# A change to a kernel

A Trainium2 kernel in raw Bass. Each change is traced through the code before it is run; then its result is given, and at the end why.

## The inputs

From the reference program:

~~~python
kernel_name = 'mk_flamingo_gated_d1_seqx_r8_b9fb14'
~~~

The reference program's inputs, by name, type and shape:

~~~text
x: float32 [128, 64, 128]
ctx_1024: float32 [128, 64, 128]
fside_Bx1xSxS2_0: float32 [128, 1, 64, 64]
g_xattn: float32 [1]
g_ffn: float32 [1]
L0_xattn_Wq: float32 [1024, 128]
L0_xattn_Wk: float32 [1024, 128]
L0_xattn_Wv: float32 [1024, 128]
L0_xattn_Wo: float32 [128, 1024]
L0_ffn_Wg: float32 [128, 8]
L0_ffn_bg: float32 [8]
L0_ffn_W1: float32 [8, 128, 256]
L0_ffn_b1: float32 [8, 256]
L0_ffn_W2: float32 [8, 256, 128]
L0_ffn_b2: float32 [8, 128]
~~~

## The kernel

This version passes the check below. Parts that the changes do not touch are left out, as marked.

~~~python
from contextlib import ExitStack
import concourse.bass as bass
from concourse import mybir
F32 = mybir.dt.float32
F32R = mybir.dt.float32r
F16 = mybir.dt.float16
ALU = mybir.AluOpType
ACT = mybir.ActivationFunctionType
AX = mybir.AxisListType
B, S, D = 128, 64, 128
H, DV = 16, 64
E, HID = 8, 256
EPS = 1e-5
P = 128
N = 512
NBANK = 8
NSCORE = 2
TILES = B // 2
GT = N // P
GB = N // S
GROUPS = B // GB
FFN_LAG = 2 * GB
JG = H // 2
C = H * DV // P
BIAS_AT = 1
CL = 4
HC = HID // P
WS = 32.0
NX, NX2, NPB, NR = 4, 3, 3, 3
FIRST, LAST = -GB, B + FFN_LAG + GB + 3
POOL_HEADS = ((1, 3), (0, 1, 3), (0, 1, 3))
STAGED = [(g, h) for g in range(len(POOL_HEADS)) for h in range(H) if h % 4 in POOL_HEADS[g]]
TAIL = 114
def within(i, n):
    return 0 <= i < n
def three_passes(e, dst, lhs, rhs, start=True, stop=True):
    e.matmul(dst, lhs[0], rhs[0], start=start, stop=False, skip_group_check=True)
    e.matmul(dst, lhs[0], rhs[1], start=False, stop=False, skip_group_check=True)
    return e.matmul(dst, lhs[1], rhs[0], start=False, stop=stop, skip_group_check=True)
def flamingo_block(nc, x, ctx, mask, g_xattn, g_ffn, Wq, Wk, Wv, Wo, Wg, bg, W1, b1, W2, b2, out):
    stack = ExitStack()
    with stack:
        def sb(name, shape, dt=F32):
            return stack.enter_context(nc.sbuf_tensor(name, shape, dt))
        def sem(name):
            return stack.enter_context(nc.semaphore(name))
        ident = sb("ident", [P, P])
        tri = sb("tri", [P, E, E])
        aH, aL = (sb(f"a{p}", [P, H, D], F16) for p in "HL")
        wvH, wvL = (sb(f"wv{p}", [P, 2, C // CL, DV, CL], F16) for p in "HL")
        woH, woL = (sb(f"wo{p}", [P, C, D], F16) for p in "HL")
        w1H, w1L = (sb(f"w1{p}", [P, E, HID], F16) for p in "HL")
        w2H, w2L = (sb(f"w2{p}", [P, E, HC, D], F16) for p in "HL")
        wgH, wgL = (sb(f"wg{p}", [P, E], F16) for p in "HL")
        b1col = sb("b1col", [P, E, HC])
        b2H, b2L = (sb(f"b2{p}", [E, D], F16) for p in "HL")
        bgrow = sb("bgrow", [P, E])
        gates = sb("gates", [P, 2])
        tanh_gates = sb("tanh_gates", [P, 2])
        out_scale = sb("out_scale", [P, 2])
        x_raw = sb("x_raw", [P, NX, GT, D])
        ctx_raw = sb("ctx_raw", [P, 2, GT, D])
        mask_raw = sb("mask_raw", [P, 2, GB, S])
        stats = sb("stats", [P, 2, GT, 6])
        meanvar = sb("meanvar", [P, 2, GT, 2])
        rstd = sb("rstd", [P, 2, GT])
        minus_half = sb("minus_half", [P, GT])
        xhat = sb("xhat", [P, GT, D])
        x2hat = sb("x2hat", [P, GT, D])
        xtH, xtL = (sb(f"xt{p}", [P, 2, N], F16) for p in "HL")
        ctH, ctL = (sb(f"ct{p}", [P, 2, N], F16) for p in "HL")
        x2tH, x2tL = (sb(f"x2t{p}", [P, 2, N], F16) for p in "HL")
        qH, qL = (sb(f"q{p}", [P, 2, JG, GB, 2, S], F16) for p in "HL")
        x2 = sb("x2", [P, NX2, GT, D])
        prob = sb("prob", [P, NPB, JG, S])
        row_max = sb("row_max", [P, NPB, JG])
        row_sum = sb("row_sum", [P, NPB, JG])
        row_inv = sb("row_inv", [P, NPB, JG])
        pt = sb("pt", [P, 2, N])
        ptH, ptL = (sb(f"pt{p}", [P, 2, N], F16) for p in "HL")
        vH, vL = (sb(f"v{p}", [P, 2, C // CL, DV, CL], F16) for p in "HL")
        vdH, vdL = (sb(f"vd{p}", [P, 2, 2, C // CL, 2, DV, CL], F16) for p in "HL")
        otH, otL = (sb(f"ot{p}", [P, 2, C, 2, S], F16) for p in "HL")
        logit_t = sb("logit_t", [E, N])
        logit = sb("logit", [P, 2, GT, E])
        logit_max = sb("logit_max", [P, 2, GT])
        expo = sb("expo", [P, 2, GT, E])
        above = sb("above", [P, GT, E, E])
        same = sb("same", [P, GT, E, E])
        rank = sb("rank", [P, GT, E])
# ... lines 91 to 98 left out
        def as_f32(tensor, pattern):
            return tensor.rearrange(pattern).bitcast(F32)
# ... lines 101 to 109 left out
        w2_raw = [y_scaled[:, :, :, :].rearrange("p a t d -> p (a t d)"),
                  x2[:, 1:3, :, :].rearrange("p a t d -> p (a t d)")]
        flat_w1 = [w[:, :, :].rearrange("p e n -> p (e n)") for w in (w1H, w1L)]
        flat_w2 = [w[:, :, :, :].rearrange("p e c d -> p (e c d)") for w in (w2H, w2L)]
        bank = [stack.enter_context(nc.psum_tensor(f"bank{i}", [P, N], F32)) for i in range(NBANK)]
        s_load = {name: sem(f"loaded_{name}") for name in (
            "Wq", "Wk", "Wv", "Wo", "Wg", "b2", "b1", "W1a", "W1b", "W2a", "W2b", "bg", "g_xattn", "g_ffn")}
        s_x = [sem(f"loaded_x{i}") for i in range(NX)]
        s_ctx = [sem(f"loaded_ctx{i}") for i in range(2)]
        s_mask = sem("loaded_mask")
        s_place = [[sem(f"placed_v{buf}{g2}") for g2 in range(2)] for buf in range(2)]
        s_store = [sem(f"stored{i}") for i in range(2)]
        s_wpe, s_xT, s_ctxT, s_x2T = sem("weights_pe"), sem("xT"), sem("ctxT"), sem("x2T")
        s_q, s_v, s_scores, s_pt, s_pv, s_wo = (sem(n) for n in ("q", "v", "scores", "pt", "pv", "wo"))
        s_hid, s_y, s_logitT, s_logit, s_pickT, s_b2 = (
            sem(n) for n in ("hid", "y", "logitT", "logit", "pickedT", "b2out"))
        s_wact, s_xT_high, s_ctxT_high, s_x2T_high = (
            sem(n) for n in ("weights_high", "xT_high", "ctxT_high", "x2T_high"))
        s_q_high, s_v_high, s_exp, s_pt_high, s_pt_out, s_o_high = (
            sem(n) for n in ("q_high", "v_high", "exp", "pt_high", "pt_out", "o_high"))
        s_q_out = [sem(f"q_out{i}") for i in range(2)]
        s_relu = [sem(f"relu{c}") for c in range(HC)]
        s_hid_high = [sem(f"hid_high{c}") for c in range(HC)]
        s_b1col, s_tanh, s_logitT_out, s_gate_exp, s_pickT_high = (
            sem(n) for n in ("b1col", "tanh", "logitT_out", "gate_exp", "pickedT_high"))
        s_wdve, s_scale = sem("weights_low"), sem("out_scale")
        s_xT_low, s_ctxT_low, s_x2T_low = sem("xT_low"), sem("ctxT_low"), sem("x2T_low")
        s_q_low = [sem(f"q_low{i}") for i in range(2)]
        s_v_low, s_max, s_shift, s_sum, s_inv, s_o_low, s_res = (
            sem(n) for n in ("v_low", "max", "shift", "sum", "inverse", "o_low", "residual"))
        s_scaled, s_b2_add, s_y_tail, s_hid_tail = (sem(n) for n in ("y_scaled", "b2_add", "y_add_tail", "hid_low_tail"))
        s_marked, s_mask_in = sem("score_banks_marked"), sem("mask_in_bank")
        s_ln = [{k: sem(f"ln{w}_{k}") for k in ("stats", "aggr", "var", "rows")} for w in range(2)]
        s_logit_in, s_gt, s_eq, s_gmax, s_gshift = (sem(n) for n in ("logit_in", "gt", "eq", "gate_max", "gate_shift"))
        s_rank, s_picked, s_psum, s_pinv, s_comb1, s_comb, s_pickT_low = (
            sem(n) for n in ("rank", "picked", "picked_sum", "picked_inv", "comb1", "comb", "pickedT_low"))
        s_zero, s_ident, s_one, s_tri, s_half, s_vzero = (
            sem(n) for n in ("ident_zero", "ident", "tri_one", "tri", "minus_half", "v_zero"))
        s_rstd = [sem(f"rstd{w}") for w in range(2)]
        s_q_pool = [sem(f"q_low_pool{i}") for i in range(2)]
        s_pt_low, s_normal, s_y_add, s_before, s_above = (
            sem(n) for n in ("pt_low", "normal", "y_add", "rank_before", "rank_add"))
        s_hid_low = [sem(f"hid_low{c}") for c in range(HC)]
        q_low_at = {}
        for i in range(2):
            by_pool = by_dve = 0
            for g in range(GROUPS):
                for h in range(i, H, 2):
                    if (g, h) in STAGED:
                        by_pool += 1
                        q_low_at[g, h] = (s_q_pool[i], by_pool)
                    else:
                        by_dve += 1
                        q_low_at[g, h] = (s_q_low[i], by_dve)
        def q_out_at(g, h):
            return s_q_out[h % 2], sum(1 for k in STAGED if k[1] % 2 == h % 2 and k <= (g, h))
        def y_added(m):
            return (s_y_add, m + 1) if m < TAIL else (s_y_tail, m + 1 - TAIL)
        def hid_lowered(m, c):
            return (s_hid_tail, m + 1 - TAIL) if c == 1 and m >= TAIL else (s_hid_low[c], m + 1)
        def x_loaded(g):
            return s_x[g % NX], 16 * (g // NX + 1)
        def ctx_loaded(g):
            return s_ctx[g % 2], 16 * (g // 2 + 1)
        def placed(t, g2):
            return s_place[t % 2][g2], 64 * (t // 2 + 1)
        score_bank, turn = bank[:NSCORE], bank[NSCORE:]
        taken, bank_of = [], {}
        def bk(*name):
            return bank_of[name]
        def evicted(name):
            kind, *at = name
            if kind == "Q":
                g, h = at
                last = q_out_at(g, h) if (g, h) in STAGED else q_low_at[g, h]
                return [(s_q_high, g * H + h + 1), last]
            if kind == "V":
# ... lines 187 to 203 left out
        def take_bank(*name):
            bank_of[name] = turn[len(taken) % len(turn)]
            taken.append(name)
            return evicted(taken[-1 - len(turn)]) if len(taken) > len(turn) else []
        block = stack.enter_context(nc.Block())
        @block.tensor
        def _(pe):
            def transposes(name, g, src, after, count):
                for freed in take_bank(name, g):
                    pe.wait_ge(*freed)
                pe.wait_ge(*after)
                for t in range(GT):
                    last = pe.transpose(bk(name, g)[:, t * P:(t + 1) * P], src[:, t, :], ident[:, :])
                last.then_inc(count, 1)
            def queries(g, h):
                for freed in take_bank("Q", g, h):
                    pe.wait_ge(*freed)
                if h == 0:
                    pe.wait_ge(s_xT_low, g + 1)
                if g == 0 and h % 4 == 0:
                    pe.wait_ge(s_wdve, h // 4 + 1)
                three_passes(pe, bk("Q", g, h)[:, :], (aH[:, h, :], aL[:, h, :]),
                             (xtH[:, g % 2, :], xtL[:, g % 2, :])).then_inc(s_q, 1)
            def values(t, g2):
                g, i = t // GT, t % GT
                for freed in take_bank("V", t, g2):
                    pe.wait_ge(*freed)
                if i == 0:
                    pe.wait_ge(s_ctxT_low, g + 1)
                if t == 0:
                    pe.wait_ge(s_wdve, H // 4 + 2)
                three_passes(pe, bk("V", t, g2)[:, :], [c[:, g % 2, i * P:(i + 1) * P] for c in (ctH, ctL)],
                             [w[:, g2, :, :, :].rearrange("p a d c -> p (a d c)") for w in (wvH, wvL)]).then_inc(s_v, 1)
            def scores(b):
# ... lines 238 to 240 left out
                if i == 0:
                    pe.wait_ge(*q_low_at[g, H - 2])
                    pe.wait_ge(*q_low_at[g, H - 1])
                    pe.wait_ge(s_ctxT_low, g + 1)
                dst = score_bank[b % NSCORE]
                for jg in range(JG):
                    lhs = [q[:, g % 2, jg, i, :, :].rearrange("p a q -> p (a q)") for q in (qH, qL)]
                    last = three_passes(pe, dst[:, jg * S:(jg + 1) * S], lhs,
                                        (ctH[:, g % 2, cols], ctL[:, g % 2, cols]), start=False)
                last.then_inc(s_scores, 1)
            def transpose_probs(b):
                for freed in take_bank("PT", b):
                    pe.wait_ge(*freed)
                pe.wait_ge(s_normal, b + 1)
                p = prob[:, b % NPB, :, :].rearrange("p j k -> p (j k)")
                for j in range(4):
                    last = pe.transpose(bk("PT", b)[:, j * P:(j + 1) * P], p[:, j * P:(j + 1) * P], ident[:, :])
                last.then_inc(s_pt, 1)
            def probs_values(b):
                t = b // 2
                for freed in take_bank("PV", b):
                    pe.wait_ge(*freed)
                pe.wait_ge(s_pt_low, b + 1)
                pe.wait_ge(*placed(t, 0))
                pe.wait_ge(*placed(t, 1))
                for c in range(C):
                    cols = slice(c * S, (c + 1) * S)
                    lhs = [v[:, t % 2, b % 2, c // CL, :, :, c % CL].rearrange("p g d -> p (g d)") for v in (vdH, vdL)]
                    last = three_passes(pe, bk("PV", b)[:, cols], lhs, (ptH[:, b % 2, cols], ptL[:, b % 2, cols]))
                last.then_inc(s_pv, 1)
            def project_out(t):
                for freed in take_bank("Wo", t):
                    pe.wait_ge(*freed)
                if t == 0:
                    pe.wait_ge(s_wdve, H // 4 + 4)
                pe.wait_ge(s_o_low, 2 * t + 2)
                for c in range(C):
                    lhs = [o[:, t % 2, c, :, :].rearrange("p b q -> p (b q)") for o in (otH, otL)]
                    last = three_passes(pe, bk("Wo", t)[:, 0:D], lhs, (woH[:, c, :], woL[:, c, :]),
                                        start=(c == 0), stop=(c == C - 1))
                last.then_inc(s_wo, 1)
            def hidden(g, e, c):
                cols = slice(c * P, (c + 1) * P)
                for freed in take_bank("hid", g, e, c):
                    pe.wait_ge(*freed)
                if e == 0 and c == 0:
                    pe.wait_ge(s_x2T_low, g + 1)
                if g == 0 and e == 0 and c == 0:
                    pe.wait_ge(s_wdve, H // 4 + 8)
                three_passes(pe, bk("hid", g, e, c)[:, :], (w1H[:, e, cols], w1L[:, e, cols]),
                             (x2tH[:, g % 2, :], x2tL[:, g % 2, :])).then_inc(s_hid, 1)
# ... lines 292 to 331 left out
            pe.transpose(bk("b1T", 0)[:, 0:E * HC], b1_raw, ident[0:E * HC, 0:E * HC]).then_inc(s_wpe, 1)
            transposes("xT", 0, xhat, (s_ln[0]["rows"], 1), s_xT)
            for s in range(FIRST, LAST):
                g, i = s // GB, s % GB
                sooner = 2 if s < 0 else 0
                eg, ei = (s - FFN_LAG) // GB, (s - FFN_LAG) % GB
                hg, hi = (s - 1 - FFN_LAG) // GB, (s - 1 - FFN_LAG) % GB
# ... lines 339 to 358 left out
                if i == 6 and within(g + 2, GROUPS):
                    transposes("xT", g + 2, xhat, (s_ln[0]["rows"], g + 3), s_xT)
                if i == 6 - sooner and within(g + 1, GROUPS):
                    transposes("ctxT", g + 1, ctx_raw[:, (g + 1) % 2], ctx_loaded(g + 1), s_ctxT)
                if i == 6 and within(g - 1, GROUPS):
                    transposes("x2T", g - 1, x2hat, (s_ln[1]["rows"], g), s_x2T)
                if i == 7 and within(g - 1, GROUPS):
                    for freed in take_bank("logitT", g - 1):
# ... lines 367 to 395 left out
        def _(act):
            def queries_high(g, h):
                act.wait_ge(s_q, g * H + h + 1)
                if h == 0 and g >= 2:
                    act.wait_ge(s_scores, GB * (g - 1))
                if h == 0 and g == 0:
                    act.wait_ge(s_wdve, H // 4 + 6)
                    act.wait_ge(s_b1col, 1)
                j, h2, g2 = h // 4, h % 4 // 2, h % 2
                act.activation(qH[:, g % 2, 2 * j + g2, :, h2, :], bk("Q", g, h)[:, :].rearrange("p (b q) -> p b q", b=GB),
                               ACT.Copy).then_inc(s_q_high, 1)
            def queries_out(g, h):
                k = STAGED.index((g, h))
                act.wait_ge(s_q, g * H + h + 1)
                if k >= NR:
                    act.wait_ge(*q_low_at[STAGED[k - NR]])
                act.activation(hid[:, k % NR, :].rearrange("p (b q) -> p b q", b=GB),
                               bk("Q", g, h)[:, :].rearrange("p (b q) -> p b q", b=GB),
                               ACT.Copy).then_inc(s_q_out[h % 2], 1)
            def hidden_relu(g, e, c):
                m = g * E + e
                k = m * HC + c
                act.wait_ge(s_hid, k + 1)
                if k >= NR:
                    act.wait_ge(*hid_lowered((k - NR) // HC, (k - NR) % HC))
                else:
                    act.wait_ge(*q_low_at[STAGED[k - NR]])
                act.activation(hid[:, k % NR, :], bk("hid", g, e, c)[:, :], ACT.Relu,
                               bias=b1col[:, e, c:c + 1]).then_inc(s_relu[c], 1)
            def hidden_high(g, e, c):
                m = g * E + e
                act.wait_ge(s_hid, m * HC + c + 1)
                if m == 0:
                    act.wait_ge(s_wdve, H // 4 + 8)
                if m >= 2:
                    act.wait_ge(s_y, m - 1)
                act.activation(hidH[:, m % 2, c, :], bk("hid", g, e, c)[:, :], ACT.Relu,
                               bias=b1col[:, e, c:c + 1]).then_inc(s_hid_high[c], 1)
            def transposed_high(name, g, high, after, freed, count):
                act.wait_ge(after, g + 1)
                if freed is not None:
                    act.wait_ge(*freed)
                act.activation(high, bk(name, g)[:, :], ACT.Copy).then_inc(count, 1)
            def mask_into_bank(b):
                g, i = b // GB, b % GB
                if b == 0:
                    act.wait_ge(s_marked, 1)
                if i == 0:
                    act.wait_ge(s_mask, 32 * (g + 1))
                if b >= NSCORE:
                    act.wait_ge(s_shift, b - NSCORE + 1)
                act.activation(score_bank[b % NSCORE][:, :].rearrange("p (j k) -> p j k", j=JG),
                               mask_raw[:, g % 2, i, :].unsqueeze(1).to_broadcast([P, JG, S]),
                               ACT.Copy, scale=WS).then_inc(s_mask_in, 1)
            for n in range(H // 4):
                act.wait_ge(s_wpe, n + 1)
                act.activation(aH[:, 4 * n:4 * n + 4, :].rearrange("p h d -> p (h d)"), bk("weights", n)[:, :],
                               ACT.Copy, scale=WS).then_inc(s_wact, 1)
            for n in range(2):
                at = H // 4 + n
                act.wait_ge(s_wpe, at + 1)
                act.activation(wvH[:, :, n, :, :], bk("weights", at)[:, :].rearrange("p (c g d) -> p g d c", c=CL, g=2),
                               ACT.Copy, scale=WS).then_inc(s_wact, 1)
            for n in range(2):
                at = H // 4 + 2 + n
                act.wait_ge(s_wpe, at + 1)
                act.activation(woH[:, 4 * n:4 * n + 4, :], bk("weights", at)[:, :].rearrange("p (c d) -> p c d", c=4),
                               ACT.Copy, scale=WS).then_inc(s_wact, 1)
            act.wait_ge(s_wpe, H // 4 + 5)
            act.activation(b1col[:, :, :].rearrange("p e c -> p (e c)"), bk("b1T", 0)[:, 0:E * HC],
                           ACT.Copy, scale=WS).then_inc(s_b1col, 1)
            act.wait_ge(s_load["Wg"], 16)
            act.activation(wgH[:, :], wg_raw, ACT.Copy, scale=WS).then_inc(s_wact, 1)
            act.wait_ge(s_load["b2"], 16)
            act.activation(b2H[:, :], b2_raw, ACT.Copy, scale=WS).then_inc(s_wact, 1)
            transposed_high("xT", 0, xtH[:, 0, :], s_xT, None, s_xT_high)
            for s in range(FIRST, LAST):
                g, i = s // GB, s % GB
                sooner = 2 if s < 0 else 0
                eg, ei = (s - FFN_LAG) // GB, (s - FFN_LAG) % GB
                if within(g + 1, GROUPS):
# ... lines 477 to 484 left out
                if within(s - 1, B):
                    p = prob[:, (s - 1) % NPB, :, :]
                    act.wait_ge(s_shift, s)
                    act.activation(p, p, ACT.Exp, scale=1.0 / WS).then_inc(s_exp, 1)
                if within(s + 1, B):
                    mask_into_bank(s + 1)
# ... lines 491 to 496 left out
                    act.wait_ge(s_pt, b + 1)
                    if b >= 2:
                        act.wait_ge(s_pv, b - 1)
                    act.activation(ptH[:, b % 2, :], bk("PT", b)[:, :], ACT.Copy).then_inc(s_pt_high, 1)
                    if b >= 2:
                        act.wait_ge(s_pt_low, b - 1)
                    act.activation(pt[:, b % 2, :], bk("PT", b)[:, :], ACT.Copy).then_inc(s_pt_out, 1)
                if within(eg, GROUPS):
                    hidden_relu(eg, ei, 0)
                if within(s - 3, B):
                    b = s - 3
                    t = b // 2
                    act.wait_ge(s_pv, b + 1)
                    if t >= 2:
                        act.wait_ge(s_wo, t - 1)
                    act.activation(otH[:, t % 2, :, b % 2, :], bk("PV", b)[:, :].rearrange("p (c q) -> p c q", c=C),
                                   ACT.Copy).then_inc(s_o_high, 1)
                if within(g + 1, GROUPS) and (g + 1, 2 * i) in STAGED:
                    queries_out(g + 1, 2 * i)
                if within(eg, GROUPS):
                    hidden_high(eg, ei, 0)
                    hidden_relu(eg, ei, 1)
                    hidden_high(eg, ei, 1)
                if i == 6 and within(g - 1, GROUPS):
                    transposed_high("x2T", g - 1, x2tH[:, (g - 1) % 2, :], s_x2T,
                                    (s_hid, HC * E * (g - 2)) if g >= 3 else None, s_x2T_high)
                if i == 6 and within(g + 2, GROUPS):
                    transposed_high("xT", g + 2, xtH[:, g % 2, :], s_xT, (s_q, H * (g + 1)) if g >= 0 else None, s_xT_high)
                if i == 6 - sooner and within(g + 1, GROUPS):
                    if g >= 1:
                        act.wait_ge(s_v, 2 * GT * g)
                    transposed_high("ctxT", g + 1, ctH[:, (g + 1) % 2, :], s_ctxT,
                                    (s_scores, GB * g) if g >= 1 else None, s_ctxT_high)
                if s == 1:
                    act.wait_ge(s_load["g_xattn"], 16)
                    act.wait_ge(s_load["g_ffn"], 16)
                    act.activation(tanh_gates[:, :], gates[:, :], ACT.Tanh).then_inc(s_tanh, 1)
                if s in (2, 3):
                    act.wait_ge(s_load["W1" + "ab"[s - 2]], 16)
                    act.activation(flat_w1[0][:, (s - 2) * 1024:(s - 1) * 1024], w1_raw[s - 2], ACT.Copy,
                                   scale=WS).then_inc(s_wact, 1)
                if s in (4, 5):
                    act.wait_ge(s_load["W2" + "ab"[s - 4]], 16)
                    act.activation(flat_w2[0][:, (s - 4) * 1024:(s - 3) * 1024], w2_raw[s - 4], ACT.Copy,
                                   scale=WS).then_inc(s_wact, 1)
                if i == 7 and within(g - 1, GROUPS):
                    act.wait_ge(s_logitT, g)
                    if g >= 2:
                        act.wait_ge(s_logit, g - 1)
                    act.activation(logit_t[:, :], bk("logitT", g - 1)[0:E, :], ACT.Copy,
                                   scale=1.0 / WS).then_inc(s_logitT_out, 1)
                if i == 0 and within(g - 2, GROUPS):
                    act.wait_ge(s_gshift, g - 1)
                    act.activation(expo[:, g % 2], expo[:, g % 2], ACT.Exp).then_inc(s_gate_exp, 1)
                if i == 2 and within(g - 2, GROUPS):
                    act.wait_ge(s_pickT, g - 1)
                    if g >= 3:
                        act.wait_ge(s_b2, g - 2)
                    act.activation(pickedT_H[:, :], bk("pickedT", g - 2)[0:E, :], ACT.Copy,
                                   scale=WS).then_inc(s_pickT_high, 1)
        @block.vector
        def _(dve):
            def weights_low(n, dst, src, high):
                dve.wait_ge(s_wact, n + 1)
                dve.scalar_tensor_tensor(dst, src, WS, high, ALU.mult, ALU.subtract).then_inc(s_wdve, 1)
            def ln_stats(w, g, src, after):
                if g:
                    dve.wait_ge(s_ln[w]["rows"], g)
                dve.wait_ge(*after)
                for t in range(GT):
                    last = dve.bn_stats(stats[:, w, t, :], src[:, t, :])
                last.then_inc(s_ln[w]["stats"], 1)
            def ln_aggr(w, g):
                dve.wait_ge(s_ln[w]["stats"], g + 1)
                for t in range(GT):
                    last = dve.bn_aggr(meanvar[:, w, t, :], stats[:, w, t, :])
                last.then_inc(s_ln[w]["aggr"], 1)
            def ln_var(w, g):
                dve.wait_ge(s_ln[w]["aggr"], g + 1)
                dve.tensor_scalar(rstd[:, w], meanvar[:, w, :, 1], EPS, None, ALU.add).then_inc(s_ln[w]["var"], 1)
            def ln_rows(w, g, src, dst, freed):
                dve.wait_ge(s_rstd[w], g + 1)
                if freed is not None:
                    dve.wait_ge(*freed)
                for t in range(GT):
                    last = dve.tensor_scalar(dst[:, t, :], src[:, t, :], meanvar[:, w, t, 0:1], rstd[:, w, t:t + 1],
                                             ALU.subtract, ALU.mult)
                last.then_inc(s_ln[w]["rows"], 1)
            def queries_low(g, h):
                dve.wait_ge(s_q_high, g * H + h + 1)
                j, h2, g2 = h // 4, h % 4 // 2, h % 2
                at = (slice(None), g % 2, 2 * j + g2, slice(None), h2, slice(None))
                dve.tensor_tensor(qL[at], bk("Q", g, h)[:, :].rearrange("p (b q) -> p b q", b=GB), qH[at],
                                  ALU.subtract).then_inc(s_q_low[h % 2], 1)
            def transposed_low(name, g, low, high, after, count):
                dve.wait_ge(after, g + 1)
                dve.tensor_tensor(low, bk(name, g)[:, :], high, ALU.subtract).then_inc(count, 1)
            def softmax_src(b):
                return score_bank[b % NSCORE][:, :].rearrange("p (j k) -> p j k", j=JG)
            ln_stats(0, 0, x_raw[:, 0], x_loaded(0))
            ln_aggr(0, 0)
            ln_var(0, 0)
            ln_rows(0, 0, x_raw[:, 0], xhat[:, :, :], None)
            for n in range(H // 4):
                weights_low(n, aL[:, 4 * n:4 * n + 4, :].rearrange("p h d -> p (h d)"), bk("weights", n)[:, :],
                            aH[:, 4 * n:4 * n + 4, :].rearrange("p h d -> p (h d)"))
            for n in range(2):
                weights_low(H // 4 + n, wvL[:, :, n, :, :],
                            bk("weights", H // 4 + n)[:, :].rearrange("p (c g d) -> p g d c", c=CL, g=2), wvH[:, :, n, :, :])
            for n in range(2):
                weights_low(H // 4 + 2 + n, woL[:, 4 * n:4 * n + 4, :],
                            bk("weights", H // 4 + 2 + n)[:, :].rearrange("p (c d) -> p c d", c=4),
                            woH[:, 4 * n:4 * n + 4, :])
            weights_low(H // 4 + 4, wgL[:, :], wg_raw, wgH[:, :])
            weights_low(H // 4 + 5, b2L[:, :], b2_raw, b2H[:, :])
            transposed_low("xT", 0, xtL[:, 0, :], xtH[:, 0, :], s_xT_high, s_xT_low)
            for s in range(FIRST, LAST):
                g, i = s // GB, s % GB
                sooner = 2 if s < 0 else 0
                pg, ph = (s - 1) // GB, (s - 1) % GB
                was_sooner = 2 if s - 1 < 0 else 0
                eg, ei = (s - FFN_LAG) // GB, (s - FFN_LAG) % GB
                yg, yi = (s - 2 - FFN_LAG) // GB, (s - 2 - FFN_LAG) % GB
                if within(yg, GROUPS):
                    m = yg * E + yi
                    if yi == 0:
# ... lines 623 to 628 left out
                    dve.tensor_tensor(y_scaled[:, m % 2], bk("y", yg, yi)[:, :].rearrange("p (t d) -> p t d", t=GT),
                                      comb[:, yg % 2, :, yi].unsqueeze(2).to_broadcast([P, GT, D]),
                                      ALU.mult).then_inc(s_scaled, 1)
                if ph == 6 and within(pg - 1, GROUPS):
                    transposed_low("x2T", pg - 1, x2tL[:, (pg - 1) % 2, :], x2tH[:, (pg - 1) % 2, :], s_x2T_high, s_x2T_low)
                if s % 2 == 0 and within((s - 6) // 2, TILES):
                    t = (s - 6) // 2
                    rg, ri = t // GT, t % GT
                    if t == 0:
                        dve.wait_ge(s_scale, 1)
                        dve.wait_ge(s_wdve, H // 4 + 10)
                    if ri == 0 and rg >= NX2:
                        dve.wait_ge(s_store[(rg - NX2) % 2], 16 * ((rg - NX2) // 2 + 1))
                    if ri == 0:
                        dve.wait_ge(*x_loaded(rg))
                    dve.wait_ge(s_wo, t + 1)
                    dve.scalar_tensor_tensor(x2[:, rg % NX2, ri, :], bk("Wo", t)[:, 0:D], out_scale[:, 0:1],
                                             x_raw[:, rg % NX, ri, :], ALU.mult, ALU.add).then_inc(s_res, 1)
                if ph == 6 and within(pg + 2, GROUPS):
                    transposed_low("xT", pg + 2, xtL[:, pg % 2, :], xtH[:, pg % 2, :], s_xT_high, s_xT_low)
# ... lines 649 to 651 left out
                if i == 4 and within(g - 2, GROUPS):
                    acc = x2[:, (g - 2) % NX2]
                    dve.wait_ge(s_b2, g - 1)
                    dve.wait_ge(*y_added((g - 2) * E + BIAS_AT - 1))
                    dve.scalar_tensor_tensor(acc, bk("b2 out", g - 2)[:, :].rearrange("p (t d) -> p t d", t=GT),
                                             out_scale[:, 1:2], acc, ALU.mult, ALU.add).then_inc(s_b2_add, 1)
                if within(g + 1, GROUPS) and (g + 1, 2 * i) not in STAGED:
                    queries_low(g + 1, 2 * i)
                if within(s // 2, TILES):
                    t, g2 = s // 2, s % 2
                    dve.wait_ge(s_v_high, s + 1)
                    dve.tensor_tensor(vL[:, g2, :, :, :].rearrange("p a d c -> p (a d c)"), bk("V", t, g2)[:, :],
                                      vH[:, g2, :, :, :].rearrange("p a d c -> p (a d c)"),
                                      ALU.subtract).then_inc(s_v_low, 1)
                m = s - 3 - FFN_LAG
                if within(m, GROUPS * E) and m >= TAIL:
                    dve.wait_ge(s_scaled, m + 1)
                    dve.wait_ge(*(y_added(m - 1) if m % E else (s_ln[1]["rows"], m // E + 1)))
                    if m % E == BIAS_AT:
                        dve.wait_ge(s_b2_add, m // E + 1)
                    acc = x2[:, m // E % NX2]
                    dve.tensor_tensor(acc, acc, y_scaled[:, m % 2], ALU.add).then_inc(s_y_tail, 1)
                if within(s - 1, B):
# ... lines 675 to 678 left out
                    dve.tensor_reduce(row_sum[:, b % NPB, :], prob[:, b % NPB, :, :], AX.X, ALU.add).then_inc(s_sum, 1)
                if within(g + 1, GROUPS) and (g + 1, 2 * i + 1) not in STAGED:
                    queries_low(g + 1, 2 * i + 1)
                if within(s, B):
# ... lines 683 to 692 left out
                if within(eg, GROUPS) and eg * E + ei >= TAIL:
# ... lines 694 to 697 left out
                    dve.tensor_tensor(hidL[:, m % 2, 1, :], hid[:, k % NR, :], hidH[:, m % 2, 1, :],
                                      ALU.subtract).then_inc(s_hid_tail, 1)
                if within(s, B):
                    dve.wait_ge(s_max, s + 1)
                    if s >= NPB:
                        dve.wait_ge(s_pt, s - NPB + 1)
                    dve.tensor_tensor(prob[:, s % NPB, :, :], softmax_src(s),
                                      row_max[:, s % NPB, :].unsqueeze(2).to_broadcast([P, JG, S]),
                                      ALU.subtract).then_inc(s_shift, 1)
                if within(s - 3, B):
                    b = s - 3
                    t = b // 2
                    dve.wait_ge(s_o_high, b + 1)
                    dve.tensor_tensor(otL[:, t % 2, :, b % 2, :], bk("PV", b)[:, :].rearrange("p (c q) -> p c q", c=C),
                                      otH[:, t % 2, :, b % 2, :], ALU.subtract).then_inc(s_o_low, 1)
                if s == 1:
                    dve.wait_ge(s_tanh, 1)
                    dve.tensor_scalar(out_scale[:, :], tanh_gates[:, :], 1.0 / (WS * WS), None,
                                      ALU.mult).then_inc(s_scale, 1)
                if s in (2, 3):
                    half = slice((s - 2) * 1024, (s - 1) * 1024)
                    weights_low(H // 4 + 4 + s, flat_w1[1][:, half], w1_raw[s - 2], flat_w1[0][:, half])
                if s in (4, 5):
                    half = slice((s - 4) * 1024, (s - 3) * 1024)
                    weights_low(H // 4 + 4 + s, flat_w2[1][:, half], w2_raw[s - 4], flat_w2[0][:, half])
                if within(g + 2, GROUPS):
                    if i == 3 - sooner:
                        ln_stats(0, g + 2, x_raw[:, (g + 2) % NX], x_loaded(g + 2))
                    if i == 4 - sooner:
                        ln_aggr(0, g + 2)
                        ln_var(0, g + 2)
                    if i == 5 - sooner:
                        ln_rows(0, g + 2, x_raw[:, (g + 2) % NX], xhat[:, :, :], (s_xT, g + 2))
                if within(g - 1, GROUPS):
                    if i == 4:
                        ln_stats(1, g - 1, x2[:, (g - 1) % NX2], (s_res, GT * g))
                        ln_aggr(1, g - 1)
                    if i == 5:
                        ln_var(1, g - 1)
                        ln_rows(1, g - 1, x2[:, (g - 1) % NX2], x2hat[:, :, :], (s_x2T, g - 1) if g >= 2 else None)
                if i == 0 and within(g - 2, GROUPS):
                    l, m, e_ = logit[:, g % 2], logit_max[:, g % 2], expo[:, g % 2]
                    dve.wait_ge(s_logit, g - 1)
                    if g == 2:
                        dve.wait_ge(s_load["bg"], 16)
                    if g >= 4:
                        dve.wait_ge(s_eq, g - 3)
                        dve.wait_ge(s_gshift, g - 3)
                    dve.tensor_tensor(l, bk("logit", g - 2)[:, 0:GT * E].rearrange("p (t e) -> p t e", t=GT),
                                      bgrow[:, :].unsqueeze(1).to_broadcast([P, GT, E]), ALU.add).then_inc(s_logit_in, 1)
                    lj = l.unsqueeze(2).to_broadcast([P, GT, E, E])
                    li = l.unsqueeze(3).to_broadcast([P, GT, E, E])
                    dve.wait_ge(s_logit_in, g - 1)
                    if g >= 3:
                        dve.wait_ge(s_picked, g - 2)
                    dve.tensor_tensor(above[:, :, :, :], lj, li, ALU.is_gt).then_inc(s_gt, 1)
                    dve.tensor_tensor(same[:, :, :, :], lj, li, ALU.is_equal).then_inc(s_eq, 1)
                    dve.tensor_reduce(m, l, AX.X, ALU.max).then_inc(s_gmax, 1)
                    dve.wait_ge(s_gmax, g - 1)
                    dve.tensor_tensor(e_, l, m.unsqueeze(2).to_broadcast([P, GT, E]), ALU.subtract).then_inc(s_gshift, 1)
                if i == 1 and within(g - 2, GROUPS):
                    dve.wait_ge(s_above, g - 1)
                    dve.tensor_reduce(rank[:, :, :], above[:, :, :, :], AX.X, ALU.add).then_inc(s_rank, 1)
# ... lines 761 to 764 left out
                    dve.scalar_tensor_tensor(picked[:, :, :], rank[:, :, :], 1.5, expo[:, g % 2], ALU.is_lt,
                                             ALU.mult).then_inc(s_picked, 1)
                    dve.wait_ge(s_picked, g - 1)
                    dve.tensor_reduce(picked_sum[:, :], picked[:, :, :], AX.X, ALU.add).then_inc(s_psum, 1)
# ... lines 769 to 771 left out
                    dve.tensor_tensor(picked[:, :, :], picked[:, :, :],
                                      picked_inv[:, :].unsqueeze(2).to_broadcast([P, GT, E]), ALU.mult).then_inc(s_comb1, 1)
                    dve.wait_ge(s_comb1, g - 1)
                    if g >= 4:
                        dve.wait_ge(s_scaled, E * (g - 3))
                    dve.tensor_scalar(comb[:, g % 2], picked[:, :, :], out_scale[:, 1:2], None, ALU.mult).then_inc(s_comb, 1)
                if i == 2 and within(g - 2, GROUPS):
                    dve.wait_ge(s_pickT_high, g - 1)
                    dve.scalar_tensor_tensor(pickedT_L[:, :], bk("pickedT", g - 2)[0:E, :], WS, pickedT_H[:, :], ALU.mult,
                                             ALU.subtract).then_inc(s_pickT_low, 1)
        @block.gpsimd
        def _(pool):
            def reciprocal_root(w, g):
                pool.wait_ge(s_ln[w]["var"], g + 1)
                pool.tensor_tensor(rstd[:, w], rstd[:, w], minus_half[:, :], ALU.pow).then_inc(s_rstd[w], 1)
            def queries_low(g, h):
                k = STAGED.index((g, h))
                j, h2, g2 = h // 4, h % 4 // 2, h % 2
                at = (slice(None), g % 2, 2 * j + g2, slice(None), h2, slice(None))
                pool.wait_ge(s_q_high, g * H + h + 1)
                pool.wait_ge(*q_out_at(g, h))
                pool.tensor_tensor(qL[at], hid[:, k % NR, :].rearrange("p (b q) -> p b q", b=GB), qH[at],
                                   ALU.subtract).then_inc(s_q_pool[h % 2], 1)
            def hidden_low(m, c):
                k = m * HC + c
                pool.wait_ge(s_relu[c], m + 1)
                pool.wait_ge(s_hid_high[c], m + 1)
                pool.tensor_tensor(hidL[:, m % 2, c, :], hid[:, k % NR, :], hidH[:, m % 2, c, :],
                                   ALU.subtract).then_inc(s_hid_low[c], 1)
            pool.memset(ident[:, :], 0.0).then_inc(s_zero, 1)
            pool.wait_ge(s_zero, 1)
# ... lines 803 to 813 left out
            for s in range(FIRST, LAST):
                g, i = s // GB, s % GB
                sooner = 2 if s < 0 else 0
                if within(g + 1, GROUPS) and (g + 1, 2 * i + 1) in STAGED:
                    queries_low(g + 1, 2 * i + 1)
# ... lines 819 to 822 left out
                if within(m, TAIL):
                    pool.wait_ge(s_scaled, m + 1)
                    pool.wait_ge(*((s_y_add, m) if m % E else (s_ln[1]["rows"], m // E + 1)))
                    if m % E == BIAS_AT:
                        pool.wait_ge(s_b2_add, m // E + 1)
                    acc = x2[:, m // E % NX2]
                    pool.tensor_tensor(acc, acc, y_scaled[:, m % 2], ALU.add).then_inc(s_y_add, 1)
                if within(s - 2, B):
# ... lines 831 to 833 left out
                    pool.tensor_tensor(ptL[:, b % 2, :], pt[:, b % 2, :], ptH[:, b % 2, :],
                                       ALU.subtract).then_inc(s_pt_low, 1)
                if within(s - 1, B):
                    b = s - 1
                    p = prob[:, b % NPB, :, :]
                    pool.wait_ge(s_inv, b + 1)
                    pool.tensor_tensor(p, p, row_inv[:, b % NPB, :].unsqueeze(2).to_broadcast([P, JG, S]),
                                       ALU.mult).then_inc(s_normal, 1)
                if within(g + 1, GROUPS) and (g + 1, 2 * i) in STAGED:
                    queries_low(g + 1, 2 * i)
                m = s - FFN_LAG
                if within(m, GROUPS * E):
                    hidden_low(m, 0)
                if within(g + 2, GROUPS) and i == 4 - sooner:
                    reciprocal_root(0, g + 2)
                if within(g - 1, GROUPS) and i == 5:
                    reciprocal_root(1, g - 1)
                if i == 0 and within(g - 2, GROUPS):
# ... lines 852 to 854 left out
                    pool.tensor_tensor(same[:, :, :, :], same[:, :, :, :],
                                       tri[:, :, :].unsqueeze(1).to_broadcast([P, GT, E, E]), ALU.mult).then_inc(s_before, 1)
                    pool.wait_ge(s_before, g - 1)
                    pool.wait_ge(s_gt, g - 1)
# ... lines 859 to 861 left out
        def _(sp):
            def load_x(g):
                if g >= NX:
                    sp.wait_ge(s_res, GT * (g - NX + 1))
                sp.dma_start(x_raw[:, g % NX, :, :],
                             x[GB * g:GB * (g + 1)].rearrange("(t b) q d -> (b q) t d", b=2)).then_inc(s_x[g % NX], 16)
            def load_ctx(g):
                if g >= 2:
                    sp.wait_ge(s_ctxT, g - 1)
                sp.dma_start(ctx_raw[:, g % 2, :, :],
                             ctx[GB * g:GB * (g + 1)].rearrange("(t b) q d -> (b q) t d", b=2)).then_inc(s_ctx[g % 2], 16)
            def load_mask(g):
                if g >= 2:
                    sp.wait_ge(s_mask_in, GB * (g - 1))
                if g >= 1:
                    sp.wait_ge(s_mask, 32 * g)
                for half in range(2):
                    sp.dma_start(mask_raw[half * S:(half + 1) * S, g % 2, :, :],
                                 mask[GB * g:GB * (g + 1), 0].rearrange("b q k -> q b k")).then_inc(s_mask, 16)
            def store(g):
                sp.wait_ge(*y_added(g * E + E - 1))
                sp.dma_start(out[GB * g:GB * (g + 1)].rearrange("(t b) q d -> (b q) t d", b=2),
                             x2[:, g % NX2]).then_inc(s_store[g % 2], 16)
            def load(name, dst, src):
                sp.dma_start(dst, src).then_inc(s_load[name], 16)
            half = E // 2
            load("Wq", wq_raw, Wq.rearrange("(h e) d -> e h d", h=H))
# ... lines 889 to 908 left out
            for s in range(FIRST, LAST):
# ... lines 910 to 920 left out
                if within(s // 2, TILES):
# ... lines 922 to 926 left out
                    sp.wait_ge(s_v_low, s + 1)
                    for src, dst in ((vH, vdH), (vL, vdL)):
                        for b2_ in range(2):
                            sp.dma_start(dst[g2 * S:(g2 + 1) * S, t % 2, b2_, :, g2].rearrange("p a d c -> p a (d c)"),
                                         src[b2_ * S:(b2_ + 1) * S, g2].rearrange("p a d c -> p a (d c)")
                                         ).then_inc(s_place[t % 2][g2], 16)
            sp.wait_ge(s_store[0], 16 * GROUPS // 2)
            sp.wait_ge(s_store[1], 16 * GROUPS // 2)
_INS = ["x", "ctx_1024", "fside_Bx1xSxS2_0", "g_xattn", "g_ffn", "L0_xattn_Wq", "L0_xattn_Wk",
        "L0_xattn_Wv", "L0_xattn_Wo", "L0_ffn_Wg", "L0_ffn_bg", "L0_ffn_W1", "L0_ffn_b1",
        "L0_ffn_W2", "L0_ffn_b2"]
def kernel(**inputs):
# ... lines 939 to 944 left out
    for name in _INS:
        a = _np.ascontiguousarray(inputs[name])
        arrays[f"in_{name}"] = a
        args.append(nc.dram_tensor(f"in_{name}", a.shape, _mybir.dt.from_np(a.dtype), kind="ExternalInput").ap())
    out = nc.dram_tensor("out_x", (B, S, D), F32, kind="ExternalOutput").ap()
# ... lines 950 to 953 left out
~~~

## The check

Each version is built for the chip and then run in the instruction-level simulator with its race detector on. The run must end, and the outputs must be finite and agree with the reference within bounds. A version can fail by a data race, a semaphore race, a deadlock, NaN or inf, wrong values, a read of memory that it has not written, or a refusal by the build. The simulator fills memory that was never written with NaN and refuses most reads of bytes that still belong to an earlier tile.

## Change 1, to the kernel above

~~~diff
--- before.py
+++ after.py
@@ -64,6 +64,7 @@
         stats = sb("stats", [P, 2, GT, 6])
         meanvar = sb("meanvar", [P, 2, GT, 2])
         rstd = sb("rstd", [P, 2, GT])
+        shift = sb("shift", [P, 2, GT])
         minus_half = sb("minus_half", [P, GT])
         xhat = sb("xhat", [P, GT, D])
         x2hat = sb("x2hat", [P, GT, D])
@@ -139,7 +140,7 @@
             sem(n) for n in ("v_low", "max", "shift", "sum", "inverse", "o_low", "residual"))
         s_scaled, s_b2_add, s_y_tail, s_hid_tail = (sem(n) for n in ("y_scaled", "b2_add", "y_add_tail", "hid_low_tail"))
         s_marked, s_mask_in = sem("score_banks_marked"), sem("mask_in_bank")
-        s_ln = [{k: sem(f"ln{w}_{k}") for k in ("stats", "aggr", "var", "rows")} for w in range(2)]
+        s_ln = [{k: sem(f"ln{w}_{k}") for k in ("stats", "aggr", "var", "shift", "rows")} for w in range(2)]
         s_logit_in, s_gt, s_eq, s_gmax, s_gshift = (sem(n) for n in ("logit_in", "gt", "eq", "gate_max", "gate_shift"))
         s_rank, s_picked, s_psum, s_pinv, s_comb1, s_comb, s_pickT_low = (
             sem(n) for n in ("rank", "picked", "picked_sum", "picked_inv", "comb1", "comb", "pickedT_low"))
@@ -436,6 +437,14 @@
                 if freed is not None:
                     act.wait_ge(*freed)
                 act.activation(high, bk(name, g)[:, :], ACT.Copy).then_inc(count, 1)
+            def ln_rows(w, g, src, dst, freed):
+                act.wait_ge(s_ln[w]["shift"], g + 1)
+                if freed is not None:
+                    act.wait_ge(*freed)
+                for t in range(GT):
+                    last = act.activation(dst[:, t, :], src[:, t, :], ACT.Identity, bias=shift[:, w, t:t + 1],
+                                          scale=rstd[:, w, t:t + 1])
+                last.then_inc(s_ln[w]["rows"], 1)
             def mask_into_bank(b):
                 g, i = b // GB, b % GB
                 if b == 0:
@@ -447,6 +456,7 @@
                 act.activation(score_bank[b % NSCORE][:, :].rearrange("p (j k) -> p j k", j=JG),
                                mask_raw[:, g % 2, i, :].unsqueeze(1).to_broadcast([P, JG, S]),
                                ACT.Copy, scale=WS).then_inc(s_mask_in, 1)
+            ln_rows(0, 0, x_raw[:, 0], xhat[:, :, :], None)
             for n in range(H // 4):
                 act.wait_ge(s_wpe, n + 1)
                 act.activation(aH[:, 4 * n:4 * n + 4, :].rearrange("p h d -> p (h d)"), bk("weights", n)[:, :],
@@ -517,6 +527,10 @@
                     hidden_high(eg, ei, 0)
                     hidden_relu(eg, ei, 1)
                     hidden_high(eg, ei, 1)
+                if i == 5 - sooner and within(g + 2, GROUPS):
+                    ln_rows(0, g + 2, x_raw[:, (g + 2) % NX], xhat[:, :, :], (s_xT, g + 2))
+                if i == 5 and within(g - 1, GROUPS):
+                    ln_rows(1, g - 1, x2[:, (g - 1) % NX2], x2hat[:, :, :], (s_x2T, g - 1) if g >= 2 else None)
                 if i == 6 and within(g - 1, GROUPS):
                     transposed_high("x2T", g - 1, x2tH[:, (g - 1) % 2, :], s_x2T,
                                     (s_hid, HC * E * (g - 2)) if g >= 3 else None, s_x2T_high)
@@ -574,14 +588,12 @@
             def ln_var(w, g):
                 dve.wait_ge(s_ln[w]["aggr"], g + 1)
                 dve.tensor_scalar(rstd[:, w], meanvar[:, w, :, 1], EPS, None, ALU.add).then_inc(s_ln[w]["var"], 1)
-            def ln_rows(w, g, src, dst, freed):
+            def ln_shift(w, g):
                 dve.wait_ge(s_rstd[w], g + 1)
-                if freed is not None:
-                    dve.wait_ge(*freed)
-                for t in range(GT):
-                    last = dve.tensor_scalar(dst[:, t, :], src[:, t, :], meanvar[:, w, t, 0:1], rstd[:, w, t:t + 1],
-                                             ALU.subtract, ALU.mult)
-                last.then_inc(s_ln[w]["rows"], 1)
+                if g:
+                    dve.wait_ge(s_ln[w]["rows"], g)
+                dve.scalar_tensor_tensor(shift[:, w], meanvar[:, w, :, 0], -1.0, rstd[:, w], ALU.mult,
+                                         ALU.mult).then_inc(s_ln[w]["shift"], 1)
             def queries_low(g, h):
                 dve.wait_ge(s_q_high, g * H + h + 1)
                 j, h2, g2 = h // 4, h % 4 // 2, h % 2
@@ -596,7 +608,7 @@
             ln_stats(0, 0, x_raw[:, 0], x_loaded(0))
             ln_aggr(0, 0)
             ln_var(0, 0)
-            ln_rows(0, 0, x_raw[:, 0], xhat[:, :, :], None)
+            ln_shift(0, 0)
             for n in range(H // 4):
                 weights_low(n, aL[:, 4 * n:4 * n + 4, :].rearrange("p h d -> p (h d)"), bk("weights", n)[:, :],
                             aH[:, 4 * n:4 * n + 4, :].rearrange("p h d -> p (h d)"))
@@ -727,14 +739,14 @@
                         ln_aggr(0, g + 2)
                         ln_var(0, g + 2)
                     if i == 5 - sooner:
-                        ln_rows(0, g + 2, x_raw[:, (g + 2) % NX], xhat[:, :, :], (s_xT, g + 2))
+                        ln_shift(0, g + 2)
                 if within(g - 1, GROUPS):
                     if i == 4:
                         ln_stats(1, g - 1, x2[:, (g - 1) % NX2], (s_res, GT * g))
                         ln_aggr(1, g - 1)
                     if i == 5:
                         ln_var(1, g - 1)
-                        ln_rows(1, g - 1, x2[:, (g - 1) % NX2], x2hat[:, :, :], (s_x2T, g - 1) if g >= 2 else None)
+                        ln_shift(1, g - 1)
                 if i == 0 and within(g - 2, GROUPS):
                     l, m, e_ = logit[:, g % 2], logit_max[:, g % 2], expo[:, g % 2]
                     dve.wait_ge(s_logit, g - 1)
~~~

### Trace

1. The hunks in order.
- Hunk 1 adds SBUF `shift`, `[P, 2, GT]` fp32, 32 bytes per partition.
- Hunk 2 adds a semaphore `"shift"` to each `s_ln[w]`.
- Hunk 3 adds ScalarE `ln_rows`. It waits `shift >= g+1` and `freed`, issues four Identity activations with pointer `bias` and `scale`, and increments `rows`.
- Hunk 4 places `ln_rows(0, 0, ...)` first in the ScalarE stream.
- Hunk 5 places ScalarE `ln_rows(0, g+2)` at `i == 5 - sooner` and `ln_rows(1, g-1)` at `i == 5`.
- Hunk 6 replaces VectorE `ln_rows` with `ln_shift`, which writes `shift[:, w]`.
- Hunks 7 and 8 swap the three VectorE call sites.

2. Values and operands. ScalarE computes `x*rstd + shift`, with `shift = (mean * -1.0) * rstd`, which equals `(x - mean)*rstd` up to fp32 rounding. `meanvar[:, w, :, 0]`, `rstd[:, w]` and `shift[:, w]` are all `[128, 4]` from partition 0. The Trainium skill, "ScalarE: Activation LUTs", states that scale and bias may be `[128,1]` pointer operands applied as one fused multiply-add, and that identity is in every table set. The semaphore names are `ln0_shift` and `ln1_shift`, distinct from `"shift"` of `s_shift`. The tensor name `shift` differs from every printed tensor name. The SBUF total cannot be formed because allocations at lines 91 to 98 are left out, and the growth is small.

3. First write and read of `shift`. `ln_shift(w, g)` writes all four columns, and ScalarE reads after `act.wait_ge(s_ln[w]["shift"], g + 1)`. Counts for w=0: g=0 in the prologue gives 1; s=-5 (g=-1, i=3) gives 2 for group 1; s=5 gives 3 for group 2; s=109 (g=13) gives 16 for group 15. For w=1: s=13 gives 1, and s=133 (g=16) gives 16. ScalarE uses the same conditions, so each wait is met by exactly one increment.

4. Overwrites of `shift`, `rstd`, `meanvar` while ScalarE still reads them. `ln_shift` has `dve.wait_ge(s_ln[w]["rows"], g)`. `rstd[:, w]` is next written by `ln_var(w, g+1)`, behind `ln_aggr` and `ln_stats`, and `ln_stats(w, g+1)` opens with a wait `rows >= g+1`. That count now comes from the last ScalarE activation of group g. The GpSimd `pow` follows `var`. ScalarE's read of `rstd` follows `s_rstd >= g+1` through the `shift` wait. `meanvar` is read by `ln_shift`, which precedes `rows` through ScalarE. All closed by the `rows` wait.

5. Waits that moved with the block. `s_rstd` stays in `ln_shift`. `freed` moves to ScalarE unchanged: `(s_xT, g+2)` before `xhat` is overwritten and `(s_x2T, g-1)` before `x2hat`. The source loads (`x_loaded`, `s_res >= GT*g`) are waited in `ln_stats`, upstream of `shift`.

6. The read of `x_raw` is now on ScalarE. Does the reload of the slot wait for it? `load_x(g)` waits `s_res >= GT*(g-NX+1)`; for g=4 that is 4, the residual of t=3, which waits `s_wo >= 4`. That projection descends from `queries(0, ·)`, `s_xT_low`, and `transposes("xT", 0)`, which waits `rows >= 1`. For g=15 the count is 48, group 11, by the same chain. The read is done before the DMA issues.

7. The read of `x2` by `ln_rows(1, G)` is now on ScalarE. Who writes `x2[:, G % NX2]` next? First the y-add with m = 8G, on GpSimd (m < 114) or VectorE (m = 120), which waits `s_ln[1]["rows"] >= m//E + 1`. The `b2 out` add waits `y_added(8G + 0)`, so it follows that add. The residual of group G+3 waits `s_store`, and the store waits `y_added(8G+7)`. Each writer sits behind `rows`.

8. Prologue aliasing. `w2_raw[1]` aliases `x2[:, 1:3]` and is consumed at s=5, before any `ln_rows(1, ·)`. Lines 101 to 109, which define the other raw views, are left out, and `xhat` may be among them. The old first write of `xhat` was in the VectorE prologue ahead of every `weights_low`, with only `s_rstd` before it. The new one is behind that same wait plus `shift`. For `x2hat` at s=13 there is no `freed`; ScalarE reaches it after `queries_high(0, 0)` waited `s_wdve >= 10` and `hidden` weights were copied at s=2..5. The low halves of W1 are VectorE reads at s=2,3, ahead of `ln_shift(1, 0)` in that queue. Their completion is implied by `s_wdve >= 14` at the t=0 residual, which feeds `s_res >= 4`, `ln_stats(1, 0)` and `shift`. Ordered.

9. Prologue deadlock? ScalarE first waits `ln0_shift >= 1`. That needs `x_loaded(0)`, VectorE's first four calls and GpSimd's `reciprocal_root(0, 0)`; the printed VectorE calls wait on nothing from ScalarE. The SyncE load order (lines 889 to 908) and GpSimd's prologue (803 to 813) are left out. The old VectorE `ln_rows(0, 0)` stood before `weights_low`, so `s_rstd[0] >= 1` and the load of x already could not depend on `s_wdve`; a dependence on bare `s_wact` appears in no printed line.

10. Steady-state cycle, w=0, at s=5. ScalarE waits `shift >= 3`. VectorE must pass its step-5 waits before `ln_shift(0, 2)`: `s_q_high` for head 10 and 11, `s_v_high >= 6`, `s_exp`, `s_o_high >= 3`, `s_wact` for `weights_low` at s=5. The last one needs ScalarE's `if s in (4, 5)` block. In the ScalarE step, that block stands after the new `ln_rows` lines: the order is `hidden_high`, new `ln_rows`, the `i == 6` blocks, `s == 1`, `s in (2, 3)`, `s in (4, 5)`. Is this a cycle?

11. Counting `s_wact`. The prologue increments 4 + 2 + 2 + 1 + 1 = 10. Then s=2 gives 11, s=3 gives 12, s=4 gives 13, s=5 gives 14. VectorE at s=5 calls `weights_low(H // 4 + 4 + 5)`, n = 13, with `dve.wait_ge(s_wact, n + 1)` = 14. In the VectorE step this call precedes `if within(g + 2, GROUPS): ... if i == 5 - sooner: ln_shift(0, g + 2)`. At s=5, g=0, i=5, `sooner` = 0, so that branch fires. VectorE therefore blocks on `s_wact >= 14` before it can issue `ln_shift(0, 2)`. ScalarE at s=5 blocks in `ln_rows(0, 2)` on `ln0_shift >= 3` before it can issue the W2b copy that makes `s_wact` 14. The value stands at 13 and `ln0_shift` at 2. No other engine increments either semaphore in the printed code. Each queue waits on the other.

12. Earlier trips. At s=-5, ScalarE waits `shift >= 2` and `s_xT >= 1`. VectorE before `ln_shift(0, 1)` needs `s_q_high` for heads up to 6 (the calls sit in left-out lines), `transposed_low("ctxT")` one step after its `transposed_high` at s=-4 onward, and `s_rstd[0] >= 2` from GpSimd at s=-6. No printed wait points past the new block, so no earlier stop is shown. Later trips (s=13 onward, including the w=1 chain through GpSimd's `reciprocal_root(1, ·)`) are never reached.

13. Weighing. Steps 2 to 8 show legal operands, written-before-read data and ordered overwrites, so no race is expected before s=5. The cycle of step 11 rests on printed lines only and depends on program order in two queues, so it occurs on every schedule. The forecast is that the run stops at s=5 with VectorE waiting for `s_wact >= 14` and ScalarE waiting for `ln0_shift >= 3`.

Verdict before the run: it deadlocks (chance of passing: 2 in 100).

### Result

The version deadlocked.

~~~text
DeadlockException: Deadlock detected!
simulate(): machine quiescent with 6 timeline(s) still parked — deadlock:
  Core 0: ACT waits for DVE, DVE waits for ACT.
  Core 0: ACT is stuck at I-17089 (EventSemaphore, just before kernel.py:445): ln0_shift (Sem187) is 2 and must be >= 3. DVE I-21630 (TensorScalarPtr, kernel.py:595) would add 1, but comes 2 instructions after I-21627, where DVE is stuck; 13 more instructions would add to it.
  Core 0: DVE is stuck at I-21627 (TensorScalarPtr, kernel.py:575): weights_high (Sem143) is 13 and must be >= 14. ACT I-17095 (Activation, kernel.py:554) would add 1, but comes 5 instructions after I-17089, where ACT is stuck.
  Core 0: PL is stuck at I-25799 (EventSemaphore, just before kernel.py:805): q_high (Sem147) is 28 and must be >= 30. ACT I-17097 (Activation, kernel.py:406) would add 1, but comes 6 instructions after I-17089, where ACT is stuck; 227 more instructions would add to it.
  Core 0: PE is stuck at I-652 (EventSemaphore, just before kernel.py:217): residual (Sem177) is 0 and must be >= 1. DVE I-21635 (TensorScalarPtr, kernel.py:657) would add 1, but comes 5 instructions after I-21627, where DVE is stuck; 63 more instructions would add to it.
  Core 0: SP is stuck at I-27748 (DMACopy, kernel.py:942): v_low (Sem171) is 6 and must be >= 7. DVE I-21637 (TensorTensor, kernel.py:675) would add 1, but comes 6 instructions after I-21627, where DVE is stuck; 121 more instructions would add to it.
~~~

## Trying a fix

Step 11 found it: ScalarE's `ln_rows(0, 2)` at s=5 waits for `ln0_shift` 3 (value 2), while VectorE's preceding `weights_low` waits for `weights_high` 14 (value 13), which the later W2b copy supplies. The copy must precede `ln_rows`; moving ScalarE's calls preserves VectorE's order.

~~~diff
--- before.py
+++ after.py
@@ -528,8 +528,4 @@
                     hidden_relu(eg, ei, 1)
                     hidden_high(eg, ei, 1)
-                if i == 5 - sooner and within(g + 2, GROUPS):
-                    ln_rows(0, g + 2, x_raw[:, (g + 2) % NX], xhat[:, :, :], (s_xT, g + 2))
-                if i == 5 and within(g - 1, GROUPS):
-                    ln_rows(1, g - 1, x2[:, (g - 1) % NX2], x2hat[:, :, :], (s_x2T, g - 1) if g >= 2 else None)
                 if i == 6 and within(g - 1, GROUPS):
                     transposed_high("x2T", g - 1, x2tH[:, (g - 1) % 2, :], s_x2T,
@@ -554,4 +550,8 @@
                     act.activation(flat_w2[0][:, (s - 4) * 1024:(s - 3) * 1024], w2_raw[s - 4], ACT.Copy,
                                    scale=WS).then_inc(s_wact, 1)
+                if i == 5 - sooner and within(g + 2, GROUPS):
+                    ln_rows(0, g + 2, x_raw[:, (g + 2) % NX], xhat[:, :, :], (s_xT, g + 2))
+                if i == 5 and within(g - 1, GROUPS):
+                    ln_rows(1, g - 1, x2[:, (g - 1) % NX2], x2hat[:, :, :], (s_x2T, g - 1) if g >= 2 else None)
                 if i == 7 and within(g - 1, GROUPS):
                     act.wait_ge(s_logitT, g)
~~~

ScalarE now raises `weights_high` to 14 before waiting for `ln0_shift`, so VectorE can reach `ln_shift(0, 2)`. The moved calls cross no block that fires in their own step except that copy, and all counts and memory stay the same. The remaining risk is a wait in the left-out PE or GpSimd lines, or the w=1 chain from s=13, which the first run never reached. The printed waits there point backwards, so passing is likely. Chance of passing: 88 in 100.

The patched version passed the check.

The run confirms that the order of the two queues was the whole fault, and that the w=1 trips and the tail, never reached before, end without a deadlock or race; it was not run on a chip. The patch cures the cycle with no new wait, and the normalisation stays on ScalarE. It gives up nothing but the place of `ln_rows` ahead of the s=5 copy, and no other printed place needs mending.

## Why change 1 failed

The deciding rule comes from the code: a queue stopped at `wait_ge` issues nothing behind it, so an increment placed later in that queue cannot release it. The `s_wact` wait also stands in the passing kernel. There `ln_rows` ran on VectorE, and no ScalarE wait on `shift` preceded the copy.

A chip would hang too (not run): the Trainium skill, "Debugging Trainium Hangs", lists unsatisfiable semaphore waits as a cause.

The trace in hindsight. Step 11 decided it, and its counts hold.

Two phrases are false. Step 10 lists `s_q_high` for heads 10 and 11 among VectorE's waits at s=5, but `(1, 11)` is in `STAGED` (11 % 4 = 3, and `POOL_HEADS[1]` is `(0, 1, 3)`), so GpSimd takes head 11 and VectorE's `queries_low` waits only for head 10. Step 12 puts `transposed_low("ctxT")` among the waits before `ln_shift(0, 1)`. The high copy is at s=-4 (`i == 6 - sooner`), and `ln_shift(0, 1)` is at s=-5, so the low half, likely in the left-out lines, comes later.

Steps 8, 9 and 12 rested partly on left-out lines. The first run reached s=5 with `ln0_shift` at 2, which settles that the prologue and s=-5 hold no earlier stop. The patched version's pass settles that no left-out alias or wait breaks the later trips.

To carry over. When a step moves to another engine behind a new semaphore wait, list for each trip the waits that precede the new increment in the producer's queue, and check that none is fed, directly or through other queues, by an instruction placed after the new wait in the waiting engine's queue. Include one-off branches such as `s in (4, 5)` that coincide with a periodic one such as `i == 5 - sooner`.
